# A change to a kernel

A Trainium2 kernel in raw Bass. Each change is traced through the code before it is run; then its result is given, and at the end why.

## The inputs

From the reference program:

~~~python
kernel_name = 'mk_conv_preact_d1_conv_nhwc768_9e1717'
_drawn_inputs = setup_inputs
def setup_inputs(seed: int = 0):
    np.random.seed(seed)
    _w = jnp.asarray
    def _rec_inputs():
        import jax
        import jax.numpy as jnp
        _gk = jax.random.key(seed)
        x = -0.0001538 + 1 * jax.random.normal(jax.random.fold_in(_gk, 1), (8, 32, 32, 768), jnp.float32)
        return x
    x = _rec_inputs()
    def _L0_conv_setup():
        import jax, jax.numpy as jnp
        import numpy as np
        B, Hs, Ws, DIM = (8, 32, 32, 768)
        NH, HD = (12, 64)
        def get_rel_pos(size, rel_pos):
            coords = jnp.arange(size)[:, None] - jnp.arange(size)[None, :] + (size - 1)
            return rel_pos[coords]
        key = jax.random.key(seed)
        ks = jax.random.split(key, 7)
        inv = 1.0 / np.sqrt(DIM)
        return {'x': jax.random.normal(ks[0], (B, Hs, Ws, DIM), jnp.float32), 'qkv_w': jax.random.normal(ks[1], (3 * DIM, DIM), jnp.float32) * inv, 'qkv_b': jax.random.normal(ks[2], (3 * DIM,), jnp.float32) * 0.02, 'proj_w': jax.random.normal(ks[3], (DIM, DIM), jnp.float32) * inv, 'proj_b': jax.random.normal(ks[4], (DIM,), jnp.float32) * 0.02, 'rel_pos_h': jax.random.normal(ks[5], (2 * Hs - 1, HD), jnp.float32) * 0.02, 'rel_pos_w': jax.random.normal(ks[6], (2 * Ws - 1, HD), jnp.float32) * 0.02}
    _L0_conv_all = _L0_conv_setup()
    _L0_conv_in = {k: v for k, v in _L0_conv_all.items() if k in ('qkv_w', 'qkv_b', 'proj_w', 'proj_b', 'rel_pos_h', 'rel_pos_w', )}
    del _L0_conv_all
    return {
        "x": x,
        "L0_conv_qkv_w": _L0_conv_in["qkv_w"],
        "L0_conv_qkv_b": _L0_conv_in["qkv_b"],
        "L0_conv_proj_w": _L0_conv_in["proj_w"],
        "L0_conv_proj_b": _L0_conv_in["proj_b"],
        "L0_conv_rel_pos_h": _L0_conv_in["rel_pos_h"],
        "L0_conv_rel_pos_w": _L0_conv_in["rel_pos_w"],
    }
def setup_inputs(seed=0):
    import zlib
    import numpy as np
    out = dict(_drawn_inputs(seed))
    spreads = {}
    factors = {'L0_conv_qkv_b': 2.739,
     'L0_conv_proj_b': 2.841,
     'L0_conv_rel_pos_h': 3.294,
     'L0_conv_rel_pos_w': 2.838}
    for name, (base, spread) in spreads.items():
        noise = np.random.default_rng([zlib.crc32(name.encode()), seed]).standard_normal(out[name].shape)
        drawn = base * np.exp(spread * noise) if base else spread * noise
        out[name] = jnp.asarray(drawn.astype(out[name].dtype))
    for name, factor in factors.items():
        out[name] = (out[name] * factor).astype(out[name].dtype)
    return out
~~~

## The kernel

This version passes the check below. Parts that the changes do not touch are left out, as marked.

~~~python
from contextlib import ExitStack
import numpy as np
import concourse.bass as bass
from concourse import mybir
F32 = mybir.dt.float32
F32R = mybir.dt.float32r
ACT = mybir.ActivationFunctionType
ALU = mybir.AluOpType
AX_X = mybir.AxisListType.X
P = 128
B, HS, WS, C = 8, 32, 32, 768
T = HS * WS
HALF = T // 2
NH, D = 12, 64
NPAIR = NH // 2
NIT = B * NPAIR
CB = C // P
KB = T // P
NREL = 2 * HS - 1
GROUP = C // 32
# ... lines 21 to 26 stand in the diff
    QK = 2 * CB
    VN = C // 2
    VG = 2 * (HALF // P)
    NG = QK + VG
    BANKS, SLOTS = 5, 4
    with ExitStack() as ctx:
        sb = lambda name, shape, dt: ctx.enter_context(nc.sbuf_tensor(name, shape, dt))
        sem = lambda name: ctx.enter_context(nc.semaphore(name))
# ... lines 35 to 52 left out
        ps = ctx.enter_context(nc.psum_tensor("ps_qkv", [P, BANKS, HALF], F32))
        ps_stat = ctx.enter_context(nc.psum_tensor("ps_stat", [P, HALF], F32))
        w_stage = x_raw[:, :, :].rearrange("p k t -> p (k t)")
        consts_in = sem("p1_consts_in")
# ... lines 57 to 66 left out
        qk_stored = [sem(f"qk_stored{i}") for i in range(SLOTS)]
        v_stored = [sem(f"v_stored{i}") for i in range(SLOTS)]
# ... lines 69 to 72 left out
        def _(sp):
# ... lines 74 to 83 left out
            def image(i, last):
                for h in range(2):
                    n = 2 * i + h
                    for g in range(QK):
                        sp.wait_ge(lo_out, n * QK + g + 1)
                        rows = slice((g % CB) * P, (g % CB + 1) * P)
                        cols = slice(h * HALF, (h + 1) * HALF)
# ... lines 91 to 93 left out
                        if h == 0 and g == 1 and not last:
                            sp.wait_ge(x_lo_done, 2 * i + 2)
                            sp.dma_start(x_raw[:, :, :], x_t[i + 1].rearrange("(p k) t -> p k t", k=CB)).then_inc(x_in, 16)
                    for g in range(VG):
                        sp.wait_ge(v_out, VG + n * VG + g + 1)
# ... lines 99 to 105 stand in the diff
                sp.wait_ge(qk_stored[s], 32 * 2 * B * QK // SLOTS)
                sp.wait_ge(v_stored[s], 16 * 2 * B * VG // SLOTS)
        @block.scalar
        def _(act):
# ... lines 110 to 122 left out
            def image(i, last):
                split_hi(2 * i + 1, 1)
                for h in range(2):
                    n = 2 * i + h
                    if h == 1 and not last:
# ... lines 128 to 147 stand in the diff
        def _(dve):
            dve.wait_ge(consts_in, 32)
            nc.vector.tensor_scalar(bias[:, CB:QK], bias[:, CB:QK], SCALE, None, ALU.mult).then_inc(dve_step, 1)
# ... lines 151 to 177 left out
            def reciprocal_deviation(i):
                base = 1 + i * STEPS + 2 * CB + 3
                dve.wait_ge(gvar_ps, i + 1)
                nc.vector.tensor_scalar(gvar[:, :], ps_stat[:, 0:2], EPS, None, ALU.add).then_inc(var_ready, 1)
                dve.wait_ge(std_ready, i + 1)
# ... lines 183 to 189 stand in the diff
                dve.wait_ge(x_hi_done, n + 1)
                nc.vector.tensor_tensor(x_lo[:, h], xh, words(x_hi[:, h]), ALU.subtract).then_inc(x_lo_done, 1)
            def image(i, last):
                normalise(2 * i + 1, 1, i)
                for h in range(2):
                    n = 2 * i + h
                    if h == 1 and not last:
                        normalise(2 * i + 2, 0, i + 1)
                    for g in range(QK):
                        s = g % SLOTS
                        if h == 0 and g == 6 and not last:
                            statistics(i + 1)
                        if h == 0 and g == 11 and not last:
                            group_variance(i + 1)
                        dve.wait_ge(hi_out, n * QK + g + 1)
                        nc.vector.scalar_tensor_tensor(out_lo[:, s, :], ps[:, g % BANKS, :], bias[:, g:g + 1],
                                                       words(out_hi[:, s, :]), ALU.add, ALU.subtract).then_inc(lo_out, 1)
                    if h == 0 and not last:
                        reciprocal_deviation(i + 1)
            statistics(0)
# ... lines 210 to 216 stand in the diff
        def _(pe):
            def group_average(done, ready, col, i):
                pe.wait_ge(ready, i + 1)
                nc.tensor.matmul(ps_stat[:, 0:2], mean4[:, :], col, start=True, stop=True).then_inc(done, 1)
            def image(i, last):
                for h in range(2):
                    n = 2 * i + h
                    pe.wait_ge(x_lo_done, n + 1)
                    for g in range(NG):
# ... lines 226 to 249 left out
                        if h == 0 and not last and g == QK - 2:
                            group_average(gmean_ps, part_mean, moments[:, :], i + 1)
                        if h == 0 and not last and g == QK + 2:
                            group_average(gvar_ps, part_var, spread[:, 0:2], i + 1)
# ... lines 254 to 263 stand in the diff
    with ExitStack() as ctx:
        sb = lambda name, shape, dt: ctx.enter_context(nc.sbuf_tensor(name, shape, dt))
        pb = lambda name, shape: ctx.enter_context(nc.psum_tensor(name, shape, F32))
        sem = lambda name: ctx.enter_context(nc.semaphore(name))
        two = lambda name, shape, dt: [sb(f"{name}{i}", shape, dt) for i in range(2)]
        q_hi = two("q_hi", [P, 2, T], F32R)
        q_lo = two("q_lo", [P, 2, T], F32R)
        q_max = two("q_max", [P, 2, T], F32R)
        k_hi = two("k_hi", [P, 2, T], F32R)
        k_lo = two("k_lo", [P, 2, T], F32R)
        v = two("v", [P, KB, P], F32)
        qp_hi = sb("qp_hi", [P, T], F32R)
        qp_lo = sb("qp_lo", [P, T], F32R)
        rel_hi = sb("rel_hi", [P, 2, P], F32R)
        rel_lo = sb("rel_lo", [P, 2, P], F32R)
# ... lines 279 to 290 stand in the diff
        ps_o = pb("ps_o", [P, T])
        aux = pb("aux", [P, T])
        own = [slice(0, D), slice(D, P)]
# ... lines 294 to 315 stand in the diff
            for a, table in enumerate(rel_tables):
                for e in range(2):
                    sp.dma_start(offs[own[e], 0, a * P + e * D:a * P + e * D + NREL], table).then_inc(consts_in, 16)
# ... lines 319 to 321 left out
            def load_qp(n):
                sp.dma_start(words(qp_hi[:, :]), q_hi_d[n]).then_inc(qp_in, 16)
                sp.dma_start(words(qp_lo[:, :]), q_lo_d[n]).then_inc(qp_in, 16)
            def load_heads(n, s):
                for dst, src in ((q_hi, q_hi_d), (k_hi, k_hi_d), (q_lo, q_lo_d), (k_lo, k_lo_d)):
                    for e in range(2):
                        sp.dma_start(words(dst[s][own[e], e, :]), src[n][own[e], :]).then_inc(heads_in, 16)
                sp.dma_start(v[s][:, :, :], v_pairs[n]).then_inc(heads_in, 16)
            def store_offs(n):
                sp.wait_ge(offs_out, 4 * (n + 1))
# ... lines 332 to 338 stand in the diff
                        sp.dma_start(rel[rows[e], :].rearrange("p (a b) -> p a b", b=WS), src).then_inc(rel_in, 16)
            def load_max_rows(n, s):
                sp.wait_ge(max_t_done, n + 1)
# ... lines 342 to 404 stand in the diff
            act.wait_ge(consts_in, 16 * 7)
            nc.scalar.activation(rel_hi[:, :, :], offs[:, 0, 0:2 * P], ACT.Identity).then_inc(consts_out, 1)
# ... lines 407 to 512 stand in the diff
            def offsets(n):
                pe.wait_ge(qp_in, 32 * (n + 1))
# ... lines 515 to 521 stand in the diff
                        if a == 0:
                            moving = q[:, half * HALF:(half + 1) * HALF]
                        else:
                            moving = q[:, :].rearrange("p (h w) -> p w h", w=WS)[:, half * WS // 2:(half + 1) * WS // 2, :]
                        mm = nc.tensor.matmul(aux[:, half * HALF:(half + 1) * HALF], table[:, a, :], moving,
# ... lines 527 to 554 stand in the diff
                    for half in range(2):
                        cols = slice(half * HALF, (half + 1) * HALF)
                        mm = nc.tensor.matmul(ps_s[:, e, cols], k[s][:, e, keys], q[s][:, e, cols],
                                              start=(j == 0), stop=(j == 2))
# ... lines 559 to 565 stand in the diff
                                          start=(kb == 0), stop=(kb == KB - 1))
# ... lines 567 to 616 stand in the diff
            values(NIT - 1, 1, KB - 1, 1)
            denominators(NIT - 1)
def project_out(nc, x_t, o_pairs, w_t, v_bias_cols, bias_cols, out_t):
    with ExitStack() as ctx:
        sb = lambda name, shape, dt: ctx.enter_context(nc.sbuf_tensor(name, shape, dt))
        sem = lambda name: ctx.enter_context(nc.semaphore(name))
# ... lines 623 to 632 left out
        ps = ctx.enter_context(nc.psum_tensor("ps_y", [P, CB, HALF], F32))
# ... lines 634 to 638 left out
        y_stored = [sem(f"y_stored{i}") for i in range(CB)]
        block = ctx.enter_context(nc.Block())
        @block.sync
        def _(sp):
# ... lines 643 to 651 left out
            def image(i, last):
                for h in range(2):
                    n = 2 * i + h
                    for g in range(CB):
                        sp.wait_ge(y_done, n * CB + g + 1)
                        sp.dma_start(out_t[i, g * P:(g + 1) * P, h * HALF:(h + 1) * HALF], y[:, g, :]).then_inc(y_stored[g], 16)
# ... lines 658 to 664 stand in the diff
                sp.wait_ge(y_stored[g], 16 * 2 * B)
        @block.scalar
# ... lines 667 to 683 left out
        def _(dve):
# ... lines 685 to 687 left out
            def split_lo(n, h):
                for k in range(CB):
                    dve.wait_ge(o_hi_done, n * CB + k + 1)
                    op = nc.vector.scalar_tensor_tensor(o_lo[:, h, k, :], o_raw[:, h, k, :], v_bias[:, k:k + 1],
                                                        words(o_hi[:, h, k, :]), ALU.add, ALU.subtract)
                op.then_inc(o_lo_done, 1)
            def finish(i, n, h):
                for g in range(CB):
# ... lines 696 to 710 stand in the diff
        def _(pe):
            pe.wait_ge(w_lo_done, 1)
            def image(i, first):
                for h in range(2):
                    n = 2 * i + h
                    pe.wait_ge(o_lo_done, n + 1)
                    for g in range(CB):
                        if not (first and h == 0):
                            pe.wait_ge(y_done, (n - 1) * CB + g + 1)
                        cols = slice(g * P, (g + 1) * P)
                        for k in range(CB):
                            for j, (w, o) in enumerate(((w_hi, o_hi), (w_hi, o_lo), (w_lo, o_hi))):
                                mm = nc.tensor.matmul(ps[:, g, :], w[:, k, cols], o[:, h, k, :],
                                                      start=(k == 0 and j == 0), stop=(k == CB - 1 and j == 2))
                        mm.then_inc(block_done, 1)
            image(0, True)
            with pe.Fori(1, B) as i:
                image(i, False)
def build(nc, io):
    scratch = lambda name, shape: nc.dram_tensor(name, shape, F32, kind="Internal").ap()
    qk_hi = [scratch(f"{n}_hi_d", (NIT, P, T)) for n in "qk"]
# ... lines 732 to 743 stand in the diff
    q = np.arange(P) // PER_GROUP
    token = np.arange(T)
    j = np.arange(HS)[:, None]
# ... lines 747 to 751 left out
def kernel(x, L0_conv_qkv_w, L0_conv_qkv_b, L0_conv_proj_w, L0_conv_proj_b, L0_conv_rel_pos_h, L0_conv_rel_pos_w):
    import concourse.bacc as bacc
    from concourse.bass_utils import run_bass_kernel_spmd
    cols = lambda v: np.ascontiguousarray(np.asarray(v).reshape(-1, P).T)
# ... lines 756 to 768 left out
    io = {n: nc.dram_tensor(n, a.shape, F32, kind="ExternalInput").ap() for n, a in arrays.items()}
    io["out_t"] = nc.dram_tensor("out_t", (B, C, T), F32, kind="ExternalOutput").ap()
# ... lines 771 to 774 left out
~~~

## The check

Each version is built for the chip and then run in the instruction-level simulator with its race detector on. The run must end, and the outputs must be finite and agree with the reference within bounds. A version can fail by a data race, a semaphore race, a deadlock, NaN or inf, wrong values, a read of memory that it has not written, or a refusal by the build. The simulator fills memory that was never written with NaN and refuses most reads of bytes that still belong to an earlier tile. The race detector takes semaphore waits and drains, with what follows from them, as order. Queue order serves between TensorE's matmuls and transposes, except in the row-tile case below; on another engine it does not order a compute instruction's write after an earlier compute instruction's read, whatever the distance. It also counts as data races, when nothing orders them, two engines on one PSUM bank and 32-partition quadrant, reads included; two matmuls from different row tiles of one tiling mode into one bank and quadrant; and two Pool instructions in which different Q7 cores both read or both write the same 16 partitions, the cores being counted from each operand's start partition. A wait on an engine's compute instruction covers its earlier compute instructions. Most reads of SBUF or PSUM bytes last written under another tensor's name are refused, padding included.

## Change 1, to the kernel above

~~~diff
--- before.py
+++ after.py
@@ -21,6 +21,8 @@
 PER_GROUP = GROUP // CB
 EPS = 1e-5
 SCALE = float(D) ** -0.5
+def positive(value):
+    return not isinstance(value, int) or value > 0
 def words(ap):
     return ap.bitcast(F32)
 def project_qkv(nc, x_t, w_t, bias_cols, group_mean, qk_hi, qk_lo, v_rows):
@@ -99,7 +101,8 @@
                         kb, c = h * (HALF // P) + g // 2, g % 2
                         dst = v_rows[i, c * (NPAIR // 2):(c + 1) * (NPAIR // 2), :, kb, :].rearrange("j p d -> p j d")
                         sp.dma_start(dst, out_v[:, g % SLOTS, :].rearrange("p (j d) -> p j d", d=P)).then_inc(v_stored[g % SLOTS], 16)
-            with sp.Fori(0, B - 1) as i:
+            image(0, False)
+            with sp.Fori(1, B - 1) as i:
                 image(i, False)
             image(B - 1, True)
             for s in range(SLOTS):
@@ -128,20 +131,23 @@
                         split_hi(2 * i + 2, 0)
                     for g in range(QK):
                         s = g % SLOTS
-                        act.wait_ge(qk_stored[s], 32 * (n * (QK // SLOTS) + g // SLOTS))
+                        if positive(32 * (n * (QK // SLOTS) + g // SLOTS)):
+                            act.wait_ge(qk_stored[s], 32 * (n * (QK // SLOTS) + g // SLOTS))
                         act.wait_ge(group_done, n * NG + g + 1)
                         nc.scalar.activation(out_hi[:, s, :], ps[:, g % BANKS, :], ACT.Identity,
                                              bias=bias[:, g:g + 1]).then_inc(hi_out, 1)
                     for g in range(VG):
                         if g == 5 and h == 0 and not last:
                             deviation(i + 1)
-                        act.wait_ge(v_stored[g % SLOTS], 16 * (n * (VG // SLOTS) + g // SLOTS))
+                        if positive(16 * (n * (VG // SLOTS) + g // SLOTS)):
+                            act.wait_ge(v_stored[g % SLOTS], 16 * (n * (VG // SLOTS) + g // SLOTS))
                         act.wait_ge(group_done, n * NG + QK + g + 1)
                         nc.scalar.activation(out_v[:, g % SLOTS, :], ps[:, (QK + g) % BANKS, 0:VN],
                                              ACT.Identity).then_inc(v_out, 1)
             deviation(0)
             split_hi(0, 0)
-            with act.Fori(0, B - 1) as i:
+            image(0, False)
+            with act.Fori(1, B - 1) as i:
                 image(i, False)
             image(B - 1, True)
         @block.vector
@@ -183,7 +189,7 @@
                 nc.vector.reciprocal(rstd[:, :], std[:, :]).then_inc(dve_step, 3)
             def normalise(n, h, i):
                 dve.wait_ge(dve_step, 1 + (i + 1) * STEPS)
-                if not (isinstance(n, int) and n == 0):
+                if positive((n - 1) * NG):
                     dve.wait_ge(group_done, (n - 1) * NG)
                 xh = x_raw[:, :, h * HALF:(h + 1) * HALF]
                 nc.vector.tensor_scalar(xh, xh, gmean[:, 0:1], rstd[:, 1:2], ALU.subtract, ALU.mult).then_inc(x_normed, 1)
@@ -210,7 +216,8 @@
             group_variance(0)
             reciprocal_deviation(0)
             normalise(0, 0, 0)
-            with dve.Fori(0, B - 1) as i:
+            image(0, False)
+            with dve.Fori(1, B - 1) as i:
                 image(i, False)
             image(B - 1, True)
         @block.tensor
@@ -254,10 +261,11 @@
             pe.wait_ge(consts_in, 32)
             group_average(gmean_ps, part_mean, moments[:, :], 0)
             group_average(gvar_ps, part_var, spread[:, 0:2], 0)
-            with pe.Fori(0, B - 1) as i:
+            image(0, False)
+            with pe.Fori(1, B - 1) as i:
                 image(i, False)
             image(B - 1, True)
-def attend(nc, qk_hi, qk_lo, v_pairs, rel_tables, one_hots, identity, rel_scratch, o_pairs):
+def attend(nc, qk_hi, qk_lo, v_pairs, rel_tables, one_hots, identity, rel_scratch, den_scratch, rec_scratch, o_pairs):
     q_hi_d, k_hi_d = qk_hi
     q_lo_d, k_lo_d = qk_lo
     SLOTS = 4
@@ -279,12 +287,16 @@
         offs = sb("offs", [P, 2, T], F32)
         rel = sb("rel", [P, T], F32)
         prob = sb("prob", [P, 2, SLOTS, T], F32)
-        psum_p = sb("psum_p", [P, 2, T], F32)
+        prob_sum = sb("prob_sum", [P, 2, T], F32)
         raw = sb("raw", [P, T], F32)
+        den = sb("den", [P, T], F32)
+        den_cols = sb("den_cols", [P, 2 * T // P], F32)
+        rec_cols = sb("rec_cols", [P, 2 * T // P], F32)
         rec = sb("rec", [P, T], F32)
         o = sb("o", [P, T], F32)
         ones = sb("ones", [P, D], F32)
         ident = sb("ident", [P, P], F32)
+        half_max = sb("half_max", [P, 4 * KB], F32)
         mx = sb("mx", [P, P], F32)
         mx_t = sb("mx_t", [2 * KB, P], F32R)
         ps_s = pb("ps_s", [P, 2, T])
@@ -294,22 +306,35 @@
         h_rows = [slice(D, D + HS), slice(0, HS)]
         w_rows = [slice(D + HS, P), slice(HS, D)]
         max_row = [slice(D, D + 1), slice(0, 1)]
-        consts_in, consts_out, memsets, dve_consts = sem("consts_in"), sem("consts_out"), sem("memsets"), sem("dve_consts")
+        consts_in, consts_out, memsets, table_lo = sem("consts_in"), sem("consts_out"), sem("memsets"), sem("table_lo")
         qp_in, heads_in, offs_stored, rel_in, max_rows_in, o_stored = (
             sem(n) for n in ("qp_in", "heads_in", "offs_stored", "rel_in", "max_rows_in", "o_stored"))
+        den_stored, den_in, rec_stored, rec_in = (sem(n) for n in ("den_stored", "den_in", "rec_stored", "rec_in"))
         offs_done, offs_out = sem("offs_done"), sem("offs_out")
         q_copied, rel_hi_done, rel_lo_done = sem("q_copied"), sem("rel_hi_done"), sem("rel_lo_done")
-        tile_done, max_done, max_t_ps, max_t_done = sem("tile_done"), sem("max_done"), sem("max_t_ps"), sem("max_t_done")
+        tile_done, max_done, max_ready, max_t_ps, max_t_done = (
+            sem(n) for n in ("tile_done", "max_done", "max_ready", "max_t_ps", "max_t_done"))
         s_done, exp_done, pv_done = sem("s_done"), sem("exp_done"), sem("pv_done")
-        sum0, sum1 = sem("sum0"), sem("sum1")
-        den_done, rec_done, raw_out, o_done = sem("den_done"), sem("rec_done"), sem("raw_out"), sem("o_done")
+        sums = [sem("sum0"), sem("sum1")]
+        den_done, den_out, rec_small, raw_out, o_done = (
+            sem(n) for n in ("den_done", "den_out", "rec_small", "raw_out", "o_done"))
         block = ctx.enter_context(nc.Block())
+        SCORES = 2 * KB
+        TILES = 2 * 2 * KB
+        PER_STEP = (0, 0, 5, 5, 5, 5, 6, 6)
+        FIRST_TILE = [sum(PER_STEP[:kb]) for kb in range(KB)]
+        MEMSETS = 7
+        CONSTS_OUT = 9
         def pairs(engine, pair):
-            pair(0, 0, True, False)
-            with engine.Fori(0, NIT // 2 - 1) as j:
-                pair(2 * j + 1, 1, False, False)
-                pair(2 * j + 2, 0, False, False)
-            pair(NIT - 1, 1, False, True)
+            for n in range(3):
+                pair(n, n % 2)
+            with engine.Fori(1, NIT // 2 - 2) as j:
+                pair(2 * j + 1, 1)
+                pair(2 * j + 2, 0)
+            for n in range(NIT - 3, NIT):
+                pair(n, n % 2)
+        def before(n, end):
+            return not isinstance(n, int) or n < end
         @block.sync
         def _(sp):
             sp.wait_ge(memsets, 1)
@@ -332,7 +357,10 @@
                 for a in range(2):
                     sp.dma_start(rel_scratch[a], offs[:, a, :]).then_inc(offs_stored, 16)
             def load_rel(n):
+                split = 4 * n if isinstance(n, int) else sp.snap(4 * n)
                 sp.wait_ge(offs_stored, 32 * (n + 1))
+                if positive(n):
+                    sp.wait_ge(rel_lo_done, split)
                 for a, rows in enumerate((h_rows, w_rows)):
                     for e in range(2):
                         src = bass.AP(rel_scratch.tensor, (a * P + e * D) * T, [[T, HS], [T + WS, HS], [1, WS]])
@@ -342,63 +370,72 @@
                 for e in range(2):
                     dst = words(q_max[s][max_row[e], e, :]).rearrange("p (a b) -> p a b", b=P)
                     sp.dma_start(dst, words(mx_t[e * KB:(e + 1) * KB, :])).then_inc(max_rows_in, 16)
+            def reshape_denominators(n):
+                sp.wait_ge(den_out, n + 1)
+                sp.dma_start(den_scratch, den[0:P:D, :]).then_inc(den_stored, 16)
+                sp.wait_ge(den_stored, 16 * (n + 1))
+                sp.dma_start(den_cols[:, :], den_scratch.rearrange("e (p j) -> (e p) j", j=2 * T // P)).then_inc(den_in, 16)
+                sp.wait_ge(rec_small, n + 1)
+                sp.dma_start(rec_scratch.rearrange("e (p j) -> (e p) j", j=2 * T // P), rec_cols[:, :]).then_inc(rec_stored, 16)
+                if positive(n):
+                    sp.wait_ge(o_done, n)
+                sp.wait_ge(rec_stored, 16 * (n + 1))
+                for e in range(2):
+                    src = bass.AP(rec_scratch.tensor, e * T, [[0, D], [1, T]])
+                    sp.dma_start(rec[own[e], :], src).then_inc(rec_in, 16)
+            def store_o(n):
+                sp.wait_ge(o_done, n + 1)
+                sp.dma_start(o_pairs[n], o[:, :]).then_inc(o_stored, 16)
             load_qp(0)
-            sp.wait_ge(memsets, 7)
+            sp.wait_ge(memsets, MEMSETS)
             load_heads(0, 0)
             store_offs(0)
-            sp.wait_ge(offs_done, 4)
             load_qp(1)
-            sp.wait_ge(consts_out, 9)
+            sp.wait_ge(consts_out, CONSTS_OUT)
             load_rel(0)
+            store_offs(1)
+            load_qp(2)
+            load_rel(1)
             load_max_rows(0, 0)
-            def pair(n, s, first, last):
-                if not last:
-                    store_offs(n + 1)
-                    if not first:
+            def pair(n, s):
+                if before(n, NIT - 2):
+                    store_offs(n + 2)
+                if before(n, NIT - 1):
+                    if positive(KB * n):
                         sp.wait_ge(pv_done, KB * n)
                     load_heads(n + 1, 1 - s)
-                    load_rel(n + 1)
-                if not first:
-                    sp.wait_ge(o_done, n)
-                    sp.dma_start(o_pairs[n - 1], o[:, :]).then_inc(o_stored, 16)
-                if not last:
+                if before(n, NIT - 3):
+                    load_qp(n + 3)
+                if before(n, NIT - 2):
+                    load_rel(n + 2)
+                if positive(n):
+                    reshape_denominators(n - 1)
+                    store_o(n - 1)
+                if before(n, NIT - 1):
                     load_max_rows(n + 1, 1 - s)
-            pair(0, 0, True, False)
-            sp.wait_ge(offs_done, 8)
-            load_qp(2)
-            with sp.Fori(0, NIT // 2 - 2) as j:
-                pair(2 * j + 1, 1, False, False)
-                sp.wait_ge(offs_done, 4 * (2 * j + 3))
-                load_qp(2 * j + 3)
-                pair(2 * j + 2, 0, False, False)
-                sp.wait_ge(offs_done, 4 * (2 * j + 4))
-                load_qp(2 * j + 4)
-            pair(NIT - 3, 1, False, False)
-            sp.wait_ge(offs_done, 4 * (NIT - 1))
-            load_qp(NIT - 1)
-            pair(NIT - 2, 0, False, False)
-            pair(NIT - 1, 1, False, True)
-            sp.wait_ge(o_done, NIT)
-            sp.dma_start(o_pairs[NIT - 1], o[:, :]).then_inc(o_stored, 16)
+            pairs(sp, pair)
+            reshape_denominators(NIT - 1)
+            store_o(NIT - 1)
             sp.wait_ge(o_stored, 16 * NIT)
         @block.gpsimd
         def _(pool):
             nc.gpsimd.memset(offs[:, 0, 0:2 * P], 0.0).then_inc(memsets, 1)
             nc.gpsimd.memset(ones[:, :], 1.0).then_inc(memsets, 1)
             for s in range(2):
+                nc.gpsimd.memset(words(k_lo[s][:, :, :]), 0.0).then_inc(memsets, 1)
                 nc.gpsimd.memset(words(q_max[s][:, :, :]), 0.0).then_inc(memsets, 1)
-                nc.gpsimd.memset(words(k_lo[s][:, :, :]), 0.0).then_inc(memsets, 1)
             nc.gpsimd.memset(mx[:, :], 0.0).then_inc(memsets, 1)
-            def pair(n, s, first, last):
+            def pair(n, s):
                 for kb in range(1, KB):
-                    pool.wait_ge(exp_done, 2 * KB * n + 2 * kb + 1)
+                    pool.wait_ge(exp_done, SCORES * n + 2 * kb + 1)
                     if kb == 1:
-                        if not first:
+                        if positive(n):
                             pool.wait_ge(den_done, n)
-                        nc.gpsimd.tensor_tensor(psum_p[:, 0, :], prob[:, 0, 0, :], prob[:, 0, 1, :], ALU.add).then_inc(sum0, 1)
+                        nc.gpsimd.tensor_tensor(prob_sum[:, 0, :], prob[:, 0, 0, :], prob[:, 0, 1, :], ALU.add).then_inc(sums[0], 1)
                     else:
-                        pool.wait_ge(sum0, (KB - 1) * n + kb - 1)
-                        nc.gpsimd.tensor_tensor(psum_p[:, 0, :], psum_p[:, 0, :], prob[:, 0, kb % SLOTS, :], ALU.add).then_inc(sum0, 1)
+                        pool.wait_ge(sums[0], (KB - 1) * n + kb - 1)
+                        nc.gpsimd.tensor_tensor(prob_sum[:, 0, :], prob_sum[:, 0, :], prob[:, 0, kb % SLOTS, :],
+                                                ALU.add).then_inc(sums[0], 1)
             pairs(pool, pair)
         @block.scalar
         def _(act):
@@ -407,106 +444,139 @@
             for s in range(2):
                 for e in range(2):
                     nc.scalar.activation(k_hi[s][own[1 - e], e, :], rel[own[1 - e], :], ACT.Identity).then_inc(consts_out, 1)
-            act.wait_ge(memsets, 7)
+            act.wait_ge(memsets, MEMSETS)
             for s in range(2):
                 for e in range(2):
                     nc.scalar.activation(k_lo[s][max_row[e], e, :], rel[max_row[e], :], ACT.Identity,
                                          scale=0.0, bias=1.0).then_inc(consts_out, 1)
-            act.wait_ge(dve_consts, 1)
+            act.wait_ge(table_lo, 1)
             def copy_offs(n):
                 for c in range(4):
                     act.wait_ge(offs_done, 4 * n + c + 1)
-                    if c == 0:
+                    if c == 0 and positive(n):
                         act.wait_ge(offs_stored, 32 * n)
                     nc.scalar.activation(offs[:, c // 2, (c % 2) * HALF:(c % 2 + 1) * HALF],
                                          aux[:, (c % 2) * HALF:(c % 2 + 1) * HALF], ACT.Identity).then_inc(offs_out, 1)
-            def rel_high(n, s):
+            def rel_high(n, s, e):
+                if e == 0:
+                    act.wait_ge(rel_in, 64 * (n + 1))
+                nc.scalar.activation(q_hi[s][h_rows[e], e, :], rel[h_rows[e], :], ACT.Identity).then_inc(rel_hi_done, 1)
+                nc.scalar.activation(q_hi[s][w_rows[e], e, :].rearrange("p (h w) -> p h w", w=WS),
+                                     rel[w_rows[e], :].rearrange("p (w h) -> p h w", h=HS), ACT.Identity).then_inc(rel_hi_done, 1)
+            def copy_q(n, s):
                 act.wait_ge(heads_in, 16 * 9 * (n + 1))
                 for e in range(2):
                     nc.scalar.activation(q_max[s][own[e], e, :], words(q_hi[s][own[e], e, :]), ACT.Identity).then_inc(q_copied, 1)
-                act.wait_ge(rel_in, 64 * (n + 1))
-                for e in range(2):
-                    nc.scalar.activation(q_hi[s][h_rows[e], e, :], rel[h_rows[e], :], ACT.Identity).then_inc(rel_hi_done, 1)
-                    nc.scalar.activation(q_hi[s][w_rows[e], e, :].rearrange("p (h w) -> p h w", w=WS),
-                                         rel[w_rows[e], :].rearrange("p (w h) -> p h w", h=HS), ACT.Identity).then_inc(rel_hi_done, 1)
+            def copy_output(n):
+                act.wait_ge(pv_done, KB * (n + 1))
+                if positive(n):
+                    act.wait_ge(o_done, n)
+                nc.scalar.activation(raw[:, :], ps_o[:, :], ACT.Identity).then_inc(raw_out, 1)
+            def copy_denominators(n):
+                act.wait_ge(den_done, n + 1)
+                if positive(n):
+                    act.wait_ge(den_stored, 16 * n)
+                nc.scalar.activation(den[:, :], aux[:, :], ACT.Identity).then_inc(den_out, 1)
             copy_offs(0)
-            rel_high(0, 0)
-            def pair(n, s, first, last):
-                if not last:
-                    copy_offs(n + 1)
+            copy_offs(1)
+            rel_high(0, 0, 0)
+            rel_high(0, 0, 1)
+            copy_q(0, 0)
+            def pair(n, s):
+                if before(n, NIT - 2):
+                    copy_offs(n + 2)
                 for kb in range(KB):
                     for e in range(2):
-                        act.wait_ge(s_done, 2 * KB * n + 2 * kb + e + 1)
-                        if kb >= SLOTS:
+                        act.wait_ge(s_done, SCORES * n + 2 * kb + e + 1)
+                        if positive(KB * n + kb - SLOTS + 1):
                             act.wait_ge(pv_done, KB * n + kb - SLOTS + 1)
-                            act.wait_ge(sum1 if e else sum0, (KB - 1) * n + max(kb - SLOTS, 1))
-                        elif not first:
-                            act.wait_ge(pv_done, KB * n + kb - SLOTS + 1)
-                            act.wait_ge(sum1 if e else sum0, (KB - 1) * n + kb - SLOTS + 1)
+                            summed = max(kb - SLOTS, 1) if kb >= SLOTS else kb - SLOTS + 1
+                            act.wait_ge(sums[e], (KB - 1) * n + summed)
                         nc.scalar.activation(prob[:, e, kb % SLOTS, :], ps_s[:, e, :], ACT.Exp).then_inc(exp_done, 1)
-                    if kb == 0 and not first:
-                        act.wait_ge(pv_done, KB * n)
-                        act.wait_ge(o_done, n - 1)
-                        nc.scalar.activation(raw[:, :], ps_o[:, :], ACT.Identity).then_inc(raw_out, 1)
-                    if kb == 3 and not last:
-                        rel_high(n + 1, 1 - s)
+                    if kb < 2 and before(n, NIT - 1):
+                        rel_high(n + 1, 1 - s, kb)
+                    if kb == 0 and positive(n):
+                        copy_output(n - 1)
+                    if kb == 1 and positive(n):
+                        copy_denominators(n - 1)
+                    if kb == 2 and before(n, NIT - 1):
+                        copy_q(n + 1, 1 - s)
             pairs(act, pair)
-            act.wait_ge(pv_done, KB * NIT)
-            act.wait_ge(o_done, NIT - 1)
-            nc.scalar.activation(raw[:, :], ps_o[:, :], ACT.Identity).then_inc(raw_out, 1)
+            copy_output(NIT - 1)
+            copy_denominators(NIT - 1)
         @block.vector
         def _(dve):
             dve.wait_ge(consts_out, 1)
             nc.vector.tensor_tensor(rel_lo[:, :, :].rearrange("p a b -> p (a b)"), offs[:, 0, 0:2 * P],
-                                    words(rel_hi[:, :, :]).rearrange("p a b -> p (a b)"), ALU.subtract).then_inc(dve_consts, 1)
-            dve.wait_ge(memsets, 7)
-            def rel_low(n, s):
-                dve.wait_ge(rel_hi_done, 4 * (n + 1))
-                for e in range(2):
-                    nc.vector.tensor_tensor(q_lo[s][h_rows[e], e, :], rel[h_rows[e], :], words(q_hi[s][h_rows[e], e, :]),
-                                            ALU.subtract).then_inc(rel_lo_done, 1)
-                    q_lo_w, q_hi_w = (x[s][w_rows[e], e, :].rearrange("p (h w) -> p h w", w=WS) for x in (q_lo, q_hi))
-                    nc.vector.tensor_tensor(q_lo_w, rel[w_rows[e], :].rearrange("p (w h) -> p h w", h=HS), words(q_hi_w),
-                                            ALU.subtract).then_inc(rel_lo_done, 1)
+                                    words(rel_hi[:, :, :]).rearrange("p a b -> p (a b)"), ALU.subtract).then_inc(table_lo, 1)
+            dve.wait_ge(memsets, MEMSETS)
+            def rel_low(n, s, e):
+                dve.wait_ge(rel_hi_done, 4 * n + 2 * e + 2)
+                nc.vector.tensor_tensor(q_lo[s][h_rows[e], e, :], rel[h_rows[e], :], words(q_hi[s][h_rows[e], e, :]),
+                                        ALU.subtract).then_inc(rel_lo_done, 1)
+                q_lo_w, q_hi_w = (x[s][w_rows[e], e, :].rearrange("p (h w) -> p h w", w=WS) for x in (q_lo, q_hi))
+                nc.vector.tensor_tensor(q_lo_w, rel[w_rows[e], :].rearrange("p (w h) -> p h w", h=HS), words(q_hi_w),
+                                        ALU.subtract).then_inc(rel_lo_done, 1)
             def row_max(n, t):
-                dve.wait_ge(tile_done, 2 * KB * n + t + 1)
-                if t == 0:
+                dve.wait_ge(tile_done, TILES * n + t + 1)
+                if t == 0 and positive(n):
+                    dve.wait_ge(max_ready, n)
+                nc.vector.reduce_max(half_max[:, t:t + 1], aux[:, (t % 2) * HALF:(t % 2 + 1) * HALF], AX_X).then_inc(max_done, 1)
+            def negate_max(n):
+                dve.wait_ge(max_done, TILES * (n + 1))
+                if positive(n):
                     dve.wait_ge(max_t_ps, n)
-                nc.vector.reduce_max(mx[:, t:t + 1], aux[:, :], AX_X).then_inc(max_done, 1)
-            def negate_max(n):
+                nc.vector.reduce_max(mx[:, 0:2 * KB], half_max[:, :].rearrange("p (t h) -> p t h", h=2), AX_X).then_inc(max_ready, 1)
                 dve.wait_ge(max_t_ps, n + 1)
-                dve.wait_ge(max_rows_in, 32 * n)
+                if positive(n):
+                    dve.wait_ge(max_rows_in, 32 * n)
                 nc.vector.tensor_scalar(mx_t[:, :], aux[0:2 * KB, 0:P], -1.0, None, ALU.mult).then_inc(max_t_done, 1)
+            def add(n, kb):
+                dve.wait_ge(exp_done, SCORES * n + 2 * kb + 2)
+                if kb == 1:
+                    if positive(n):
+                        dve.wait_ge(den_done, n)
+                    nc.vector.tensor_tensor(prob_sum[:, 1, :], prob[:, 1, 0, :], prob[:, 1, 1, :], ALU.add).then_inc(sums[1], 1)
+                else:
+                    dve.wait_ge(sums[1], (KB - 1) * n + kb - 1)
+                    nc.vector.tensor_tensor(prob_sum[:, 1, :], prob_sum[:, 1, :], prob[:, 1, kb % SLOTS, :],
+                                            ALU.add).then_inc(sums[1], 1)
+            def invert_denominators(n):
+                dve.wait_ge(den_in, 16 * (n + 1))
+                if positive(n):
+                    dve.wait_ge(rec_stored, 16 * n)
+                nc.vector.reciprocal(rec_cols[:, :], den_cols[:, :]).then_inc(rec_small, 1)
             def normalise(n):
-                dve.wait_ge(den_done, n + 1)
-                nc.vector.reciprocal(rec[:, :], aux[:, :]).then_inc(rec_done, 1)
-                dve.wait_ge(rec_done, n + 1)
+                dve.wait_ge(rec_in, 32 * (n + 1))
                 dve.wait_ge(raw_out, n + 1)
-                dve.wait_ge(o_stored, 16 * n)
+                if positive(n):
+                    dve.wait_ge(o_stored, 16 * n)
                 nc.vector.tensor_tensor(o[:, :], raw[:, :], rec[:, :], ALU.mult).then_inc(o_done, 1)
-            rel_low(0, 0)
-            for t in range(2 * KB):
+            rel_low(0, 0, 0)
+            rel_low(0, 0, 1)
+            for t in range(TILES):
                 row_max(0, t)
             negate_max(0)
-            def pair(n, s, first, last):
+            def pair(n, s):
                 for kb in range(KB):
-                    if kb == 1 and not first:
+                    if kb >= 2:
+                        add(n, kb - 1)
+                    elif kb == 0 and positive(n):
+                        add(n - 1, KB - 1)
+                    if kb < 2 and before(n, NIT - 1):
+                        rel_low(n + 1, 1 - s, kb)
+                    if before(n, NIT - 1):
+                        for t in range(FIRST_TILE[kb], FIRST_TILE[kb] + PER_STEP[kb]):
+                            row_max(n + 1, t)
+                    if kb == 3 and positive(n):
+                        invert_denominators(n - 1)
+                    if kb == 6 and positive(n):
                         normalise(n - 1)
-                    if kb >= 1:
-                        dve.wait_ge(exp_done, 2 * KB * n + 2 * kb + 2)
-                    if kb == 1:
-                        nc.vector.tensor_tensor(psum_p[:, 1, :], prob[:, 1, 0, :], prob[:, 1, 1, :], ALU.add).then_inc(sum1, 1)
-                    elif kb > 1:
-                        dve.wait_ge(sum1, (KB - 1) * n + kb - 1)
-                        nc.vector.tensor_tensor(psum_p[:, 1, :], psum_p[:, 1, :], prob[:, 1, kb % SLOTS, :], ALU.add).then_inc(sum1, 1)
-                    if not last and kb == 3:
-                        rel_low(n + 1, 1 - s)
-                    if not last and kb >= 4:
-                        for t in range(4 * (kb - 4), 4 * (kb - 3)):
-                            row_max(n + 1, t)
-                if not last:
+                if before(n, NIT - 1):
                     negate_max(n + 1)
             pairs(dve, pair)
+            add(NIT - 1, KB - 1)
+            invert_denominators(NIT - 1)
             normalise(NIT - 1)
         @block.tensor
         def _(pe):
@@ -515,7 +585,10 @@
                 for c in range(4):
                     a, half = c // 2, c % 2
                     if c < 2:
-                        pe.wait_ge(max_t_done, n)
+                        if positive(n - 1):
+                            pe.wait_ge(max_t_done, n - 1)
+                        elif isinstance(n, int) and n == 1:
+                            pe.wait_ge(offs_out, 4)
                     else:
                         pe.wait_ge(offs_out, 4 * n + c - 1)
                     for j, (table, q) in enumerate(((rel_hi, qp_hi), (rel_hi, qp_lo), (rel_lo, qp_hi))):
@@ -527,28 +600,31 @@
                                               start=(j == 0), stop=(j == 2))
                     mm.then_inc(offs_done, 1)
             def max_tile(n, s, t):
-                e, qb = t // KB, t % KB
+                e, qb, half = t // (2 * KB), t // 2 % KB, t % 2
                 if t == 0:
-                    pe.wait_ge(offs_out, 4 * (n + 1))
-                    pe.wait_ge(rel_lo_done, 4 * (n + 1))
+                    if before(n, NIT - 1):
+                        pe.wait_ge(offs_out, 4 * (n + 2))
+                    if positive(n - 1):
+                        pe.wait_ge(den_out, n - 1)
                     pe.wait_ge(heads_in, 16 * 9 * (n + 1))
-                else:
-                    pe.wait_ge(max_done, 2 * KB * n + t)
-                for half in range(2):
-                    mm = nc.tensor.matmul(aux[:, half * HALF:(half + 1) * HALF], q_hi[s][:, e, qb * P:(qb + 1) * P],
-                                          k_hi[s][:, e, half * HALF:(half + 1) * HALF], start=True, stop=True)
+                if t >= 2:
+                    pe.wait_ge(max_done, TILES * n + t - 1)
+                if t % (2 * KB) == 0:
+                    pe.wait_ge(rel_hi_done, 4 * n + 2 * e + 2)
+                mm = nc.tensor.matmul(aux[:, half * HALF:(half + 1) * HALF], q_hi[s][:, e, qb * P:(qb + 1) * P],
+                                      k_hi[s][:, e, half * HALF:(half + 1) * HALF], start=True, stop=True)
                 mm.then_inc(tile_done, 1)
             def transpose_max(n):
-                pe.wait_ge(max_done, 2 * KB * (n + 1))
+                pe.wait_ge(max_ready, n + 1)
                 nc.tensor.transpose(aux[:, 0:P], mx[:, :], ident[:, :]).then_inc(max_t_ps, 1)
-            def scores(n, s, e, kb, first):
+            def scores(n, s, e, kb):
                 keys = slice(kb * P, (kb + 1) * P)
                 if kb == 0 and e == 0:
                     pe.wait_ge(heads_in, 16 * 9 * (n + 1))
                     pe.wait_ge(rel_lo_done, 4 * (n + 1))
                     pe.wait_ge(q_copied, 2 * (n + 1))
-                if not (first and kb == 0):
-                    pe.wait_ge(exp_done, 2 * KB * n + 2 * (kb - 1) + e + 1)
+                if positive(SCORES * n + 2 * (kb - 1) + e + 1):
+                    pe.wait_ge(exp_done, SCORES * n + 2 * (kb - 1) + e + 1)
                 for j, (k, q) in enumerate(((k_hi, q_hi), (k_hi, q_lo), (k_lo, q_max))):
                     if j == 2 and kb == 0 and e == 0:
                         pe.wait_ge(max_rows_in, 32 * (n + 1))
@@ -559,7 +635,7 @@
                 mm.then_inc(s_done, 1)
             def values(n, s, kb, half):
                 if half == 0:
-                    pe.wait_ge(exp_done, 2 * KB * n + 2 * kb + 2)
+                    pe.wait_ge(exp_done, SCORES * n + 2 * kb + 2)
                 for e in range(2):
                     cols = slice(half * HALF, (half + 1) * HALF)
                     mm = nc.tensor.matmul(ps_o[own[e], cols], v[s][:, kb, own[e]], prob[:, e, kb % SLOTS, cols],
@@ -567,50 +643,50 @@
                 if half == 1:
                     mm.then_inc(pv_done, 1)
             def denominators(n):
-                pe.wait_ge(sum0, (KB - 1) * (n + 1))
-                pe.wait_ge(sum1, (KB - 1) * (n + 1))
+                if before(n, NIT - 3):
+                    pe.wait_ge(offs_out, 4 * (n + 4))
+                if before(n, NIT - 1):
+                    pe.wait_ge(max_t_done, n + 2)
+                for e in range(2):
+                    pe.wait_ge(sums[e], (KB - 1) * (n + 1))
                 for half in range(2):
                     for e in range(2):
                         cols = slice(half * HALF, (half + 1) * HALF)
-                        mm = nc.tensor.matmul(aux[own[e], cols], ones[:, :], psum_p[:, e, cols], start=True, stop=True)
+                        mm = nc.tensor.matmul(aux[own[e], cols], ones[:, :], prob_sum[:, e, cols], start=True, stop=True)
                 mm.then_inc(den_done, 1)
-            pe.wait_ge(memsets, 7)
-            pe.wait_ge(consts_out, 9)
-            pe.wait_ge(dve_consts, 1)
+            pe.wait_ge(memsets, MEMSETS)
+            pe.wait_ge(consts_out, CONSTS_OUT)
+            pe.wait_ge(table_lo, 1)
             offsets(0)
-            for t in range(2 * KB):
+            offsets(1)
+            for t in range(TILES):
                 max_tile(0, 0, t)
             transpose_max(0)
-            def pair(n, s, first, last):
-                if not last:
-                    offsets(n + 1)
+            def pair(n, s):
+                if before(n, NIT - 2):
+                    offsets(n + 2)
                 for kb in range(KB):
-                    tiles = [] if last or kb < 4 else list(range(4 * (kb - 4), 4 * (kb - 3)))
-                    scores(n, s, 0, kb, first)
-                    if tiles:
-                        max_tile(n + 1, 1 - s, tiles[0])
-                    scores(n, s, 1, kb, first)
-                    if tiles:
-                        max_tile(n + 1, 1 - s, tiles[1])
-                    if kb == 0:
-                        if not first:
-                            values(n - 1, 1 - s, KB - 1, 0)
-                            values(n - 1, 1 - s, KB - 1, 1)
-                    else:
-                        if kb == 1 and not first:
-                            if not last:
-                                pe.wait_ge(offs_out, 4 * (n + 2))
-                            denominators(n - 1)
-                            pe.wait_ge(raw_out, n)
-                        values(n, s, kb - 1, 0)
+                    t, tiles = FIRST_TILE[kb], PER_STEP[kb] if before(n, NIT - 1) else 0
+                    scores(n, s, 0, kb)
+                    for i in range(tiles - tiles // 3 - 2):
+                        max_tile(n + 1, 1 - s, t + i)
+                    t += max(tiles - tiles // 3 - 2, 0)
+                    scores(n, s, 1, kb)
+                    for i in range(tiles // 3):
+                        max_tile(n + 1, 1 - s, t + i)
+                    t += tiles // 3
+                    if kb == 1 and positive(n):
+                        denominators(n - 1)
+                        pe.wait_ge(raw_out, n)
+                    if kb >= 1 or positive(n):
+                        m, ms, mkb = (n, s, kb - 1) if kb else (n - 1, 1 - s, KB - 1)
+                        values(m, ms, mkb, 0)
                         if tiles:
-                            max_tile(n + 1, 1 - s, tiles[2])
-                        values(n, s, kb - 1, 1)
+                            max_tile(n + 1, 1 - s, t)
+                        values(m, ms, mkb, 1)
                         if tiles:
-                            max_tile(n + 1, 1 - s, tiles[3])
-                    if kb == 3 and not first and not last:
-                        pe.wait_ge(rec_done, n)
-                if not last:
+                            max_tile(n + 1, 1 - s, t + 1)
+                if before(n, NIT - 1):
                     transpose_max(n + 1)
             pairs(pe, pair)
             values(NIT - 1, 1, KB - 1, 0)
@@ -658,7 +734,8 @@
                     if not last:
                         sp.wait_ge(o_lo_done, n + 1)
                         load(i + 1, h)
-            with sp.Fori(0, B - 1) as i:
+            image(0, False)
+            with sp.Fori(1, B - 1) as i:
                 image(i, False)
             image(B - 1, True)
             for g in range(CB):
@@ -696,15 +773,19 @@
                     dve.wait_ge(block_done, n * CB + g + 1)
                     if g == 0:
                         dve.wait_ge(x_in[h], 16 * (i + 1))
-                    dve.wait_ge(y_stored[g], 16 * n)
+                    if positive(16 * n):
+                        dve.wait_ge(y_stored[g], 16 * n)
                     nc.vector.scalar_tensor_tensor(y[:, g, :], ps[:, g, :], bias[:, g:g + 1], x_res[:, h, g, :],
                                                    ALU.add, ALU.add).then_inc(y_done, 1)
             split_lo(0, 0)
             split_lo(1, 1)
-            with dve.Fori(0, B - 1) as i:
+            def image(i):
                 for h in range(2):
                     finish(i, 2 * i + h, h)
                     split_lo(2 * i + h + 2, h)
+            image(0)
+            with dve.Fori(1, B - 1) as i:
+                image(i)
             for h in range(2):
                 finish(B - 1, 2 * (B - 1) + h, h)
         @block.tensor
@@ -732,12 +813,14 @@
     qk_lo = [scratch(f"{n}_lo_d", (NIT, P, T)) for n in "qk"]
     v_d = scratch("v_d", (NIT, P, KB, P))
     rel_scratch = scratch("rel_d", (2, P, T))
+    den_scratch, rec_scratch = scratch("den_d", (2, T)), scratch("rec_d", (2, T))
     o_d = scratch("o_d", (NIT, P, T))
     by_image = lambda ap: ap.rearrange("(i j) p t -> i (j p) t", j=NPAIR)
     project_qkv(nc, io["x_t"], io["qkv_w_t"], io["qk_bias"], io["group_mean"],
                 [by_image(a) for a in qk_hi], [by_image(a) for a in qk_lo],
                 v_d.rearrange("(i j) p k d -> i j p k d", j=NPAIR))
-    attend(nc, qk_hi, qk_lo, v_d, (io["rel_h_t"], io["rel_w_t"]), io["one_hots"], io["identity"], rel_scratch, o_d)
+    attend(nc, qk_hi, qk_lo, v_d, (io["rel_h_t"], io["rel_w_t"]), io["one_hots"], io["identity"], rel_scratch,
+           den_scratch, rec_scratch, o_d)
     project_out(nc, io["x_t"], o_d.rearrange("(i j) p t -> i j p t", j=NPAIR), io["proj_w_t"], io["v_bias"],
                 io["proj_bias"], io["out_t"])
 def shape_constants():
~~~

### Trace

1. The hunks in order.
 - `positive`: helper that drops waits on non-positive constants.
 - project_qkv: image 0 peeled from four `Fori` loops; `qk_stored`, `v_stored` and `group_done` waits guarded.
 - attend allocation: `prob_sum` (renamed), `den`, `den_cols`, `rec_cols`, `half_max`, DRAM `den_scratch` and `rec_scratch`, new semaphores; `pairs` peels three pairs at each end.
 - SP: `load_rel` gains a `rel_lo_done` wait; new `reshape_denominators` and `store_o`; prologue now runs `store_offs(1)`, `load_qp(2)`, `load_rel(1)`; each pair works two ahead on `offs`/`rel`.
 - Pool: `k_lo`/`q_max` memset order, sum names.
 - ACT: `rel_high` split by head, `copy_q`, `copy_output`, `copy_denominators`, `copy_offs(1)` in the prologue.
 - DVE: half-tile maxima, `add`, small reciprocal.
 - PE: `offsets` two ahead, half tiles in `aux`, new schedule.
 - project_out: image 0 peeled, `y_stored` guarded. build: two DRAM tensors passed on.

2. Peeling. `pairs` runs n = 0, 1, 2; then j from 1 to 21 (NIT = 48, NIT//2 - 2 = 22), giving n = 3 to 44; then 45, 46, 47. Slots stay n % 2, since 2j+1 uses 1 and 2j+2 uses 0. `before(n, NIT - 3)` is true for a loop register; the largest looped n is 44 < 45, so the test is exact. `load_qp(n + 3)` reaches 47. Guarded waits dropped are all for values at or below 0. In `normalise` of project_qkv, n = 1 gives (n - 1) * NG = 0 and drops only a zero wait. This closes.

3. Space. Per partition in attend: five pairs of 8 KiB tensors are 80, `v` 8, `qp` 8, `rel_hi/lo` 2, `offs` 8, `rel` 4, `prob` 32, `prob_sum` 8, `raw`, `den`, `rec`, `o` 16, and about 2 of small tiles: about 168 KiB against about 208 usable. PSUM: `ps_s` 8 KiB, `ps_o` 4, `aux` 4 fill 16 KiB as before. `half_max` is 32 columns, TILES = 32, so each t has its column.

4. PE prologue. `offsets(0)` needs `qp_in` 32; c = 2, 3 wait for `offs_out` 1 and 2. `offsets(1)` needs `qp_in` 64, and at c < 2 `pe.wait_ge(offs_out, 4)`. SP issues `load_qp(1)` after `store_offs(0)`, which waited for `offs_out` 4, so the `qp` reads of n = 0 have finished. `copy_offs(1)` on ACT waits `offs_stored` 32 before overwriting `offs`. No cycle: each of these advances on earlier steps.

5. DRAM `rel_scratch` is a single (2, P, T) buffer. `store_offs(n)` writes it and `load_rel(n)` reads it through `bass.AP(rel_scratch.tensor, ...)`. Question: who holds `store_offs(n+1)` until the reads of `load_rel(n)` have finished? `store_offs` has just one wait, `sp.wait_ge(offs_out, 4 * (n + 1))`, directly followed by the two stores; by the line numbers nothing is hidden between.
 - Before the change: `store_offs(1)` waited for `offs_out` 8. ACT made those in `copy_offs(1)`, placed after `rel_high(0, 0)`, which waited `rel_in` 64. The read was thus ordered through ACT.
 - After, a middle pair, n = 10: `store_offs(12)` waits `offs_out` 52 from `copy_offs(12)` at the start of ACT's pair 10. In pair 9 ACT ran `rel_high(10, ..., 0)` with `rel_in` 64 * 11, covering `load_rel(10)`; the needed one is `load_rel(11)`.

6. Correction of step 5's middle trip: ACT's pair 9 runs `rel_high(n + 1)` with n + 1 = 10, and SP issues `load_rel(n + 2)` = `load_rel(11)` in its pair 9. So before `store_offs(12)` in pair 10, only `rel_in` 64 * 11 = 704 (loads 0 to 10) has been seen by ACT. `load_rel(11)` is issued after `sp.wait_ge(rel_lo_done, 44)`, and its completion `rel_in` 768 is waited for only in `rel_high(11)`, in ACT's pair 10 at kb = 0, after `copy_offs(12)`. Between those two DMAs SP waits in `reshape_denominators(8)`, `store_o(8)`, `load_max_rows(10)` (`max_t_done` 11) and then `offs_out` 52. `max_t_done` 11 comes from maxima of pair 10, which need `rel_hi_done` for 10, not `rel_in` 768. None of them waits for load 11's `rel_in`. In the steady state too, no wait on `rel_in` orders the pair.

7. The first trip makes this concrete. SP's prologue:
 - `load_rel(0)`: waits `offs_stored` 32 and issues four reads of `rel_scratch`, counting on `rel_in`.
 - `store_offs(1)`: waits `offs_out` 8 and issues two writes over the same bytes.
 
 On ACT the order is `copy_offs(0)`, `copy_offs(1)`, then `rel_high(0, 0, 0)`, whose `act.wait_ge(rel_in, 64 * (n + 1))` is the first wait on `rel_in`. So `offs_out` 8 is reached without it. PE's `offsets(1)` depends only on `qp_in` and `offs_out`. Could another wait help? SP's own earlier waits (`memsets`, `consts_out`) all precede the loads' issue. `load_rel(1)` waits `rel_lo_done` 4, which implies `rel_in` 64, but it stands after `store_offs(1)`.

8. Does the shared SP queue order them? The Trainium skill's DMA page, under "Two DMAs through the same engine are not ordered", says nothing orders DMAs across the 16 engines, and that the completion semaphore is the ordering an author has. The four reads and the two writes split differently over engines, so a write can land while a read is pending. The check likewise does not take queue order for a write after an earlier read. This is a write-after-read race on DRAM, and the stale case would put offsets of pair 1 into `rel` of pair 0.

9. Remaining places. `rel` in SBUF is safe: `load_rel(n)` waits `rel_lo_done` 4n, and `rel_low` follows the matching `rel_high`. `rec_scratch`: its write for n follows `store_o(n - 1)`, which waited `o_done` n, after `rec_in`. `den_scratch`: its rewrite follows `rec_small` n, after `den_in`. `rec` waits `o_done` n before being overwritten. `aux` halves: `max_tile` t >= 2 waits for the maximum of tile t - 2, and t = 0 waits for `offs_out` and `den_out`. `denominators` waits for `max_t_done` and `offs_out`. The tile counts 5+5+5+5+6+6 give 32; for 5 tiles the split is 2, 1, 1, 1 and for 6 it is 2, 2, 1, 1. These close.

10. Weighing: no deadlock or build fault appears ahead of step 7. The unordered pair `load_rel(0)` / `store_offs(1)` is met early in attend, on every schedule, since no wait chain joins them. The forecast is a data race on `rel_scratch`.

Verdict before the run: it fails with a data race (chance of passing: 5 in 100).

### Result

The version failed with a data race.

~~~text
RaceCondition: Single-core race (core 0)
WRITE(rel_d) without proper synchronization with prior op READ(rel_d) that updates rel_in to 16, but this WRITE only waited on rel_in >= 0. Both are SDMA packets (numbered per (queue, engine) ring, over the whole run, in the order their producers registered them): prior is packets on HWDGE queue of SP (qSPDynamicHW) engines 0,1,2,3,4,5,6,7,8,9,10,11,12,13,14,15 (#550 on engine 0); current is packets on HWDGE queue of SP (qSPDynamicHW) engines 0,1,2,3,4,5,6,7,8,9,10,11,12,13,14,15 (#554 on engine 0): the two DMAs spray these bytes over their engines differently (or the simulator does not know w [cut]
Prior Instruction I-3957 :  SP DMACopy wait:S[offs_stored]>=32 out=[dt.float32@rel_set+65536:[[1024, 32], [32, 32], [1, 32]]] in=[dt.float32@rel_d_set:[[1024, 32], [1056, 32], [1, 32]]] queue=qSPDynamicHW mode=Copy oob_is_err=True cce_op=AluOpType.bypass single_packet=False ant_dge_precooked=True  update:S[rel_in]+=16
Current Instruction I-3962 :  SP DMACopy wait:S[offs_out]>=8 out=[dt.float32@rel_d_set:[[1024, 128], [1, 1024]]] in=[dt.float32@offs_set:[[2048, 128], [1, 1024]]] queue=qSPDynamicHW mode=Copy oob_is_err=True cce_op=AluOpType.bypass single_packet=False ant_dge_precooked=True  update:S[offs_stored]+=16
~~~

## Trying a fix

Step 7 found this pair: I-3957 is a read of `load_rel(0)` in `rel_d`, I-3962 a write of `store_offs(1)`, with `rel_in` waited only to 0. `store_offs(n)` must wait for `64 * n`, which covers both the prologue and steady-state trips.

~~~diff
--- before.py
+++ after.py
@@ -355,4 +355,6 @@
             def store_offs(n):
                 sp.wait_ge(offs_out, 4 * (n + 1))
+                if positive(n):
+                    sp.wait_ge(rel_in, 64 * n)
                 for a in range(2):
                     sp.dma_start(rel_scratch[a], offs[:, a, :]).then_inc(offs_stored, 16)
~~~

Each pair adds 64 to `rel_in`, so the wait covers every read of loads 0 to n - 1 before the scratch is rewritten. Those loads are already issued on SP, so no cycle arises. The patch takes no memory. The risks left are one more register expression in SP's loop and a later race hidden behind this one; the `aux`, `rec` and `den` chains close when followed through, so a pass is likely. Chance of passing: 84 in 100.

The patched version passed the check.

The run confirms that a wait for `rel_in` at `64 * n` in `store_offs(n)` removes the reported race, and no second fault shows; the patched version was not run on a chip. It covers the reads in prologue and loop alike, since `load_rel(n - 1)` brings `rel_in` to exactly `64 * n`. It gives up the overlap of these stores, and of the DMAs that SP issues behind them, with the previous reads.

## Why change 1 failed

The deciding rule comes from the Trainium skill's page "DMA: Bandwidth & Descriptors" and the message. Within one ring a later write follows an earlier read, but nothing orders DMAs across engines, so these need a waited completion semaphore. Before the change, `copy_offs(1)` stood in `pair(0)`, after `rel_high(0, 0)` had waited `rel_in` 64. A chip could thus be harmed, with pair 1's offsets entering `rel` for pair 0 (not run).

The trace in hindsight. The forecast of a data race was right. Step 7 decided it, naming the very pair in the message, and holds. Step 8 supplied the rule across engines, which holds too. Its sentence that the check does not take queue order for a write after an earlier read is false for DMA packets in one ring, where the later write is ordered; here the reads and writes of the same bytes spread over the engines differently, as the message says. The failing run settles the prologue pair only. The steady-state pair of step 6, `load_rel(11)` against `store_offs(12)`, was not reached by that run; step 6 shows only that no wait on `rel_in` covers it (704 against 768). In the patched version `store_offs(12)` waits for 768, which covers it. The `aux`, `den_scratch` and `rec_scratch` closings of step 9 are consistent with the patched version passing. No step rested on left-out lines.

To carry over. When a producer is moved one iteration further ahead over a single DRAM scratch buffer, find which wait showed the previous reads complete and check that it still precedes the next store; where the reads and the writes of the same bytes can fall on different DMA engines, issue order from one queue does not replace it.
